# A change to a kernel

A Trainium2 kernel in raw Bass. Each change is traced through the code before it is run; then its result is given, and at the end why.

## The inputs

From the reference program:

~~~python
kernel_name = 'mk_sandwich_d1_jaxref_r8_5b6e8d'
~~~

The reference program's inputs, by name, type and shape:

~~~text
L0_attn_x: float32 [1, 2048, 128]
L0_attn_W_DQ: float32 [128, 32]
L0_attn_W_UQ: float32 [32, 128]
L0_attn_W_QR: float32 [32, 64]
L0_attn_W_DKV: float32 [128, 32]
L0_attn_W_UK: float32 [32, 128]
L0_attn_W_UV: float32 [32, 128]
L0_attn_W_KR: float32 [128, 4]
L0_attn_W_O: float32 [128, 128]
L0_ffn_w1_w: float32 [512, 128]
L0_ffn_w1_s: float32 [512]
L0_ffn_w2_w: float32 [512, 128]
L0_ffn_w2_s: float32 [512]
L0_ffn_h1_w: float32 [512, 512]
L0_ffn_h1_s: float32 [512]
L0_ffn_h2_w: float32 [512, 512]
L0_ffn_h2_s: float32 [512]
L0_ffn_w3_w: float32 [128, 512]
L0_ffn_w3_s: float32 [128]
~~~

## The kernel

This version passes the check below.

~~~python
from contextlib import ExitStack
import numpy as np
import concourse.bass as bass
from concourse import mybir
F32 = mybir.dt.float32
F32R = mybir.dt.float32r
BF16 = mybir.dt.bfloat16
ALU = mybir.AluOpType
ACT = mybir.ActivationFunctionType
S = 2048
D = 128
H, DH, DR = 16, 8, 4
DQK = DH + DR
LAT = 32
HID = 512
MB = HID // 128
TILE = 512
NT = S // TILE
NB = TILE // 128
KB = S // 128
NQ = H // 4
PARTS = 3
ROWS = PARTS * PARTS * DQK
VW = DH + 1
EPS = 1e-5
SCALE = 1.0 / float(np.sqrt(np.float32(DQK)))
HI = float(np.exp(80.0 * SCALE))
LO = float(np.exp(-80.0 * SCALE))
PBUF = 4
SLOTS = 3
def steps():
    out = []
    for t in range(NT):
        blocks = []
        for d in range(NB):
            blocks += [NB * t + d] + [t * d + n for n in range(t)] if DIAG_FIRST else [t * d + n for n in range(t)] + [NB * t + d]
        out += [(t, i, kb, max(0, kb - NB * t) * 128) for i, kb in enumerate(blocks)]
    return out
DIAG_FIRST = True
STEPS = steps()
NSTEP = len(STEPS)
KEYS_USED = [1 + max(s for s, (t, _, kb, _) in enumerate(STEPS) if t == NT - 1 and kb // NB == c) for c in range(NT)]
LAST = [NB * (t + 1) * (t + 2) // 2 for t in range(NT)]
EDGE = 7
EVACUATE, TURN, NORMALISE = 1, 3, 3
LAG = 2
SLOT = [h % SLOTS for h in range(2 * NSTEP)]
SLOT_USED = [max(u for u in range(h - 2 * NSTEP, h) if SLOT[u % (2 * NSTEP)] == SLOT[h]) + 1 for h in range(2 * NSTEP)]
LO_STEPS = (28, 30, 32)
LO_PIECES = len(LO_STEPS) * (NQ - 1)
LO_COLS = -(-(3 + 2 * MB) * HID // (LO_PIECES * 128)) * 128
LNB = 4
LN2_ORDER = [("att", 0), ("ffn", 0), ("att", 1), ("att", 2), ("ffn", 1), ("att", 3), ("ffn", 2), ("ffn", 3)]
LN2_NTH = {what: NT + n for n, what in enumerate(LN2_ORDER)}
LN2_SLOT = {what: (NT + n) % LNB for n, what in enumerate(LN2_ORDER)}
FFN_PLAN = [("h1", 1, 0), ("h1", 2, 0), ("h1", 3, 0), ("gate", 0, 1), ("up", 0, 1), ("gate", 1, 1), ("up", 1, 1), ("h2", 0, 0),
            ("gate", 2, 1), ("up", 2, 1), ("h2", 1, 0), ("gate", 3, 1), ("up", 3, 1), ("h2", 2, 0), ("h2", 3, 0),
            ("h1", 0, 1), ("down", 0, 0)]
FF_BANKS = 6
def ffn_counts():
    signals = {"mm": ("gate", "up", "h1", "h2", "down"), "act": ("gate", "h1", "h2", "down"), "dve": ("gate", "up"),
               "low": ("h1", "h2"), "u": ("up",)}
    at, total = {}, {}
    for kind, tiles in (("first", (1,)), ("mid", (0, 1)), ("last", (0,))):
        for name, stages in signals.items():
            n = 0
            for pos, (stage, m, tile) in enumerate(FFN_PLAN):
                if tile in tiles:
                    n += stage in stages
                    at[kind, name, pos] = n
            total[kind, name] = n
    return at, total
AT, TOTAL = ffn_counts()
def build(nc, x, wdown, wup, table, ident, mask, wo, w12, h12, w3, scales, out):
    with ExitStack() as ctx:
        def sb(name, shape, dt=F32, stack=ctx):
            return stack.enter_context(nc.sbuf_tensor(name, shape, dt))
        def sem(name):
            return ctx.enter_context(nc.semaphore(name))
        x_sb = sb("x_sb", [128, KB, D])
        attn = sb("attn", [128, KB, D])
        id_sb = sb("id_sb", [128, 128])
        wo_sb = sb("wo_sb", [128, D])
        sc_sb = sb("sc_sb", [128, 4 * MB + 1])
        w12h = sb("w12h", [128, 2, HID], F32R)
        h12h = sb("h12h", [128, 2, MB, HID], F32R)
        w3h = sb("w3h", [128, MB, D], F32R)
        w_lo = sb("w_lo", [128, LO_PIECES * LO_COLS], F32R)
        w12l = w_lo[:, 0:2 * HID].rearrange("p (g m) -> p g m", g=2)
        w3l = w_lo[:, 2 * HID:3 * HID].rearrange("p (k m) -> p k m", k=MB)
        h12l = w_lo[:, 3 * HID:11 * HID].rearrange("p (g k m) -> p g k m", g=2, k=MB)
        stat = sb("stat", [128, LNB, NB, 6])
        mv = sb("mv", [128, LNB, NB, 2])
        var_eps = sb("var_eps", [128, LNB, NB])
        rstd = sb("rstd", [128, LNB, NB])
        neg_half = sb("neg_half", [128, NB])
        lo_max = sb("lo_max", [128, LO_PIECES])
        lo_any = sb("lo_any", [128, 1])
        ones_col = sb("ones_col", [128, 1])
        lo_flag = sb("lo_flag", [1, 1])
        half_sc = sb("half_sc", [128, 2, MB])
        split = ExitStack()
        parts = [[sb(f"part{n}{b}", [128, PARTS, TILE], BF16, stack=split) for b in range(2)] for n in range(3)]
        resid = [[sb(f"resid{n}{b}", [128, TILE], stack=split) for b in range(2)] for n in range(3)]
        rope = [sb(f"rope{i}", [128, TILE], stack=split) for i in range(3)]
        split.close()
        x1 = sb("x1", [128, KB, D])
        yb = sb("yb", [128, 2, NB, D])
        attnT = sb("attnT", [128, TILE])
        xn2 = sb("xn2", [128, 2, NB, D])
        xTh = sb("xTh", [128, S], F32R)
        xTl = sb("xTl", [128, S], F32R)
        y_sb = sb("y_sb", [128, TILE])
        acc_sb = sb("acc_sb", [128, TILE])
        rcp = sb("rcp", [128, NB, 4])
        o_y = sb("o_y", [128, NB, D])
        att = ExitStack()
        w_raw = sb("w_raw", [128, 2 * MB * HID], stack=att)
        v_all = sb("v_all", [128, KB, NQ, 4 * VW], stack=att)
        v_quad = sb("v_quad", [128, KB, 4, VW], stack=att)
        k_st = sb("k_st", [ROWS, NT, 4 * TILE], BF16, stack=att)
        q_st = sb("q_st", [ROWS, NT, 4 * TILE], BF16, stack=att)
        msk = sb("msk", [128, 128], stack=att)
        zeros = sb("zeros", [128, NB * 4 * VW], stack=att)
        up_sb = sb("up_sb", [128, 512], F32R, stack=att)
        lo_rows = sb("lo_rows", [128, 1], stack=att)
        proj = ExitStack()
        wd_sb = sb("wd_sb", [128, 3 * 128], stack=proj)
        up_raw = sb("up_raw", [128, 512], stack=proj)
        xn = sb("xn", [128, KB, D], stack=proj)
        xnT = sb("xnT", [128, 2, TILE], stack=proj)
        tab = sb("tab", [128, NT, 2, TILE], stack=proj)
        up_hi = sb("up_hi", [128, 512], F32R, stack=proj)
        c_sb = [sb(f"c{i}_sb", [128, TILE], F32R, stack=proj) for i in range(2)]
        proj.close()
        p_sb = sb("p_sb", [128, PBUF, 4, TILE], stack=att)
        att.close()
        ffn = ExitStack()
        g_h = [sb(f"g{i}h", [128, MB, TILE], F32R, stack=ffn) for i in range(3)]
        g_l = [sb(f"g{i}l", [128, MB, TILE], F32R, stack=ffn) for i in range(3)]
        g_f = [sb(f"gf{i}", [128, TILE], stack=ffn) for i in range(4)]
        t_f = [sb(f"tf{i}", [128, TILE], stack=ffn) for i in range(2)]
        r_f = [sb(f"rf{i}", [128, TILE], stack=ffn) for i in range(2)]
        u_f = [sb(f"uf{i}", [128, TILE], stack=ffn) for i in range(2)]
        ffn.close()
        ps = ctx.enter_context(nc.psum_tensor("ps", [128, 8, TILE], F32))
        B_TR, B_C, B_RA, B_RB, B_QC, B_KC, B_V = 0, 1, 3, 4, 5, 6, 7
        B_ACC = 6
        B_MID = [7, 6, 6, 7]
        B_FLAG, B_XT, B_YT = 6, 6, 7
        qk_dram = [nc.dram_tensor(f"qk_parts{t}", [2, NQ, PARTS, DQK, 4, TILE], BF16).ap() for t in range(NT)]
        x_in = [sem(f"x_in{t}") for t in range(NT)]
        tab_in = [sem(f"tab_in{t}") for t in range(NT)]
        id_in = sem("id_in")
        wd_in = sem("wd_in")
        up_in = sem("up_in")
        late_in = sem("late_in")
        ffnw_in = [sem(f"ffnw_in{i}") for i in range(2)]
        up_split = sem("up_split")
        lo_rows_set = sem("lo_rows_set")
        ffnw_split = sem("ffnw_split")
        filled = sem("filled")
        stats_done = sem("stats_done")
        stats_seen = sem("stats_seen")
        mv_done = sem("mv_done")
        var_ready = sem("var_ready")
        rstd_ready = sem("rstd_ready")
        scales_ready = sem("scales_ready")
        xn_ready = sem("xn_ready")
        tr_done = sem("tr_done")
        xnT_ready = sem("xnT_ready")
        down_done = sem("down_done")
        c_hi = sem("c_hi")
        c_lo = sem("c_lo")
        up_done = sem("up_done")
        v_copied = sem("v_copied")
        rope_mul = sem("rope_mul")
        rope_done = sem("rope_done")
        part0 = [sem(f"part0_{n}") for n in range(3)]
        resid0 = [sem(f"resid0_{n}") for n in range(3)]
        part1 = [sem(f"part1_{n}") for n in range(3)]
        part2 = [sem(f"part2_{n}") for n in range(3)]
        parts_out = [sem(f"parts_out{t}") for t in range(NT)]
        k_in = [sem(f"k_in{t}") for t in range(NT)]
        q_in = [sem(f"q_in{t}") for t in range(NT)]
        v_in = sem("v_in")
        scores_done = sem("scores_done")
        exp_done = sem("exp_done")
        clip_done = sem("clip_done")
        pv_done = sem("pv_done")
        acc_zero = sem("acc_zero")
        acc_out = sem("acc_out")
        accT_done = sem("accT_done")
        rcp_done = sem("rcp_done")
        attn_done = sem("attn_done")
        lo_step = sem("lo_step")
        flag_mm = sem("flag_mm")
        flag_ready = sem("flag_ready")
        at_done = sem("at_done")
        attnT_ready = sem("attnT_ready")
        wo_done = sem("wo_done")
        y_copied = sem("y_copied")
        ln_sub = sem("ln_sub")
        ln_mul = sem("ln_mul")
        x1_ready = sem("x1_ready")
        xn2_sub = sem("xn2_sub")
        xn2_ready = sem("xn2_ready")
        t2_done = sem("t2_done")
        xTh_ready = sem("xTh_ready")
        xTl_ready = sem("xTl_ready")
        ff_mm = sem("ff_mm")
        ff_act = sem("ff_act")
        ff_dve = sem("ff_dve")
        g_low = sem("g_low")
        u_low = sem("u_low")
        uh_ready = sem("uh_ready")
        yT_done = sem("yT_done")
        o_ready = sem("o_ready")
        oy_copied = sem("oy_copied")
        o_out = sem("o_out")
        block = ctx.enter_context(nc.Block())
        DOWNS, UPS = 4, 5
        OUTS = 3 * PARTS
        FILLS = 6
        def run(extra, key):
            for what, *args in extra.get(key, []):
                what(*args)
        def run_between(extra, t, stage, m):
            if isinstance(t, int):
                run(extra, (t, stage, m))
        def ffn_tiles(eng, segment):
            segment(-1, "first", None)
            segment(0, "mid", "first")
            with eng.Fori(1, NT - 1) as t:
                segment(t, "mid", "mid")
            segment(NT - 1, "last", "mid")
        def products(kind):
            return [(pos, stage, m) for pos, (stage, m, _) in enumerate(FFN_PLAN) if (kind, "mm", pos) in AT]
        def base(name, t):
            return 0 if isinstance(t, int) and t < 0 else t * TOTAL["mid", name] + TOTAL["first", name]
        def done(name, t, kind, prev, pos, before=False):
            if not before:
                return base(name, t) + AT[kind, name, pos] if (kind, name, pos) in AT else None
            if prev is None or (prev, name, pos) not in AT:
                return None
            return base(name, t) - (TOTAL[prev, name] - AT[prev, name, pos])
        def gelu_buffer(pos):
            return [p for p, (stage, _, _) in enumerate(FFN_PLAN) if stage in ("h1", "h2")].index(pos) % len(g_f)
        def earlier(stages, pos, step, n_all):
            order = [p for p, (stage, _, _) in enumerate(FFN_PLAN) if stage in stages]
            i = order.index(pos) - step
            return order[i % n_all], i < 0
        def wait(eng, semaphore, value):
            if not isinstance(value, int) or value > 0:
                eng.wait_ge(semaphore, value)
        def quads(eng, step, tail):
            for s in range(EDGE):
                step(0, s)
            with eng.Fori(0, NQ - 1) as q:
                for s in range(EDGE, NSTEP):
                    step(q, s)
                for s in range(EDGE):
                    step(q + 1, s)
            for s in range(EDGE, NSTEP):
                step(NQ - 1, s)
            tail()
        @block.sync
        def _(sp):
            x_t = x.rearrange("o (t n p) d -> t p (o n) d", t=NT, p=128)
            def load_x(t):
                sp.dma_start(x_sb[:, NB * t:NB * (t + 1), :], x_t[t]).then_inc(x_in[t], 16)
            def load_table(t):
                sp.dma_start(tab[:, t, :, :], table[:, :, t * TILE:(t + 1) * TILE].rearrange("g p n -> p g n")).then_inc(tab_in[t], 16)
            load_x(0)
            sp.dma_start(id_sb[:], ident).then_inc(id_in, 16)
            sp.dma_start(wd_sb[:], wdown).then_inc(wd_in, 16)
            sp.dma_start(up_raw[:], wup).then_inc(up_in, 16)
            load_x(1)
            load_table(0)
            load_x(2)
            load_x(3)
            for t in range(1, NT):
                load_table(t)
            sp.dma_start(msk[:], mask).then_inc(late_in, 16)
            sp.dma_start(wo_sb[:], wo).then_inc(late_in, 16)
            sp.dma_start(sc_sb[:], scales).then_inc(late_in, 16)
            def load_q(quad, t):
                src = qk_dram[t][0, bass.ds(quad, 1)].rearrange("o i d h n -> (o i d) (h n)")
                sp.dma_start(q_st[:, t, :], src.unsqueeze(1).to_broadcast([PARTS * DQK, PARTS, 4 * TILE])).then_inc(q_in[t], 16)
            def load_k(quad, t):
                for i in range(PARTS):
                    src = qk_dram[t][1, bass.ds(quad, 1)].rearrange("o j d h n -> (o d) j (h n)")
                    sp.dma_start(k_st[i * PARTS * DQK:(i + 1) * PARTS * DQK, t, :], src).then_inc(k_in[t], 16)
            def load_first(t):
                sp.wait_ge(parts_out[t], 16 * OUTS)
                load_k(0, t)
                load_q(0, t)
            def store_part(t, n, i):
                sp.wait_ge((part0, part1, part2)[i][n], t + 1)
                if n < 2:
                    dst = qk_dram[t][n, :, i, 0:DH]
                else:
                    dst = qk_dram[t][:, :, i, DH:DQK].rearrange("x q d h n -> (x q) d h n")
                sp.dma_start(dst.rearrange("q d h n -> q (d h) n"), parts[n][t % 2][:, i, :]).then_inc(parts_out[t], 16)
            for t in range(NT):
                for n, i in ((0, 0), (1, 0), (0, 1), (1, 1), (2, 0), (0, 2), (1, 2), (2, 1), (2, 2)):
                    store_part(t, n, i)
                if t > 0:
                    load_first(t - 1)
            load_first(NT - 1)
            sp.dma_start(w_raw[:, 0:2 * HID].rearrange("p (g m) -> p g m", g=2), w12.rearrange("g p m -> p g m")).then_inc(ffnw_in[0], 16)
            sp.dma_start(w_raw[:, 2 * HID:2 * HID + MB * D].rearrange("p (k m) -> p k m", k=MB),
                         w3.rearrange("(k p) m -> p k m", p=128)).then_inc(ffnw_in[0], 16)
            sp.wait_ge(ffnw_split, 4)
            sp.dma_start(w_raw[:, :].rearrange("p (g k m) -> p g k m", g=2, k=MB),
                         h12.rearrange("g (k p) m -> p g k m", p=128)).then_inc(ffnw_in[1], 16)
            with sp.Fori(0, NQ - 1) as q:
                for t in range(NT - 1):
                    sp.wait_ge(scores_done, q * (2 * NSTEP) + 2 * LAST[t])
                    load_q(q + 1, t)
                for c in range(NT):
                    sp.wait_ge(scores_done, q * (2 * NSTEP) + 2 * KEYS_USED[c])
                    load_k(q + 1, c)
                load_q(q + 1, NT - 1)
            out_t = out.rearrange("o (n p) d -> p (o n) d", p=128)
            def store(t):
                sp.dma_start(out_t[:, bass.ds(t * NB, NB), :], x1[:, bass.ds(t * NB, NB), :]).then_inc(o_out, 16)
            with sp.Fori(0, NT - 1) as t:
                sp.wait_ge(o_ready, t + 2)
                store(t)
            sp.wait_ge(o_ready, NT + 1)
            store(NT - 1)
            sp.wait_ge(o_out, 16 * NT)
        @block.gpsimd
        def _(pool):
            pool.memset(neg_half[:], -0.5).then_inc(filled, 1)
            pool.memset(v_all[:], 1.0).then_inc(filled, 1)
            pool.memset(zeros[:], 0.0).then_inc(filled, 1)
            pool.memset(ones_col[:], 1.0).then_inc(filled, 1)
            pool.memset(w_lo[:, 11 * HID:].bitcast(F32), 0.0).then_inc(filled, 1)
            pool.wait_ge(filled, 5)
            def inverse_root(nth, slot):
                pool.wait_ge(var_ready, nth + 1)
                pool.tensor_tensor(rstd[:, slot, :], var_eps[:, slot, :], neg_half[:], ALU.pow).then_inc(rstd_ready, 1)
            def last_part(n, t):
                pool.wait_ge(part1[n], t + 1)
                pool.tensor_tensor(parts[n][t % 2][:, 2, :], resid[n][t % 2][:], parts[n][t % 2][:, 1, :],
                                   ALU.subtract).then_inc(part2[n], 1)
            inverse_root(0, 0)
            inverse_root(1, 1)
            pool.wait_ge(up_split, 1)
            pool.tensor_tensor(up_sb[:], up_raw[:], up_hi[:].bitcast(F32), ALU.subtract).then_inc(up_split, 1)
            inverse_root(2, 2)
            inverse_root(3, 3)
            for t in range(NT):
                pool.wait_ge(rope_mul, t + 1)
                wait(pool, resid0[2], t)
                pool.tensor_tensor(rope[2][:], rope[0][:], rope[1][:], ALU.add).then_inc(rope_done, 1)
                for n in range(3):
                    last_part(n, t)
            def v_stage(quad, c):
                return pool.tensor_tensor(v_quad[:, NB * c:NB * (c + 1), :, :].rearrange("p k h v -> p k (h v)"),
                                          v_all[:, NB * c:NB * (c + 1), bass.ds(quad, 1), :].rearrange("p k o v -> p k (o v)"),
                                          zeros[:].rearrange("p (k v) -> p k v", k=NB), ALU.add)
            pool.wait_ge(v_copied, NT)
            for c in range(NT):
                v_stage(0, c).then_inc(v_in, 1)
            raw12 = w_raw[:, 0:2 * HID].rearrange("p (g m) -> p g m", g=2)
            raw3 = w_raw[:, 2 * HID:2 * HID + MB * D].rearrange("p (k m) -> p k m", k=MB)
            rawh = w_raw[:, :].rearrange("p (g k m) -> p g k m", g=2, k=MB)
            pool.wait_ge(ffnw_in[0], 32)
            def hi(dst, src):
                flat = zeros[:, 0:1]
                for _ in range(len(src.shape) - 2):
                    flat = flat.unsqueeze(1)
                pool.tensor_tensor(dst, src, flat.to_broadcast(src.shape), ALU.add).then_inc(ffnw_split, 1)
            hi(w12h[:], raw12)
            hi(w3h[:], raw3)
            pool.wait_ge(ffnw_split, 2)
            pool.tensor_tensor(w12l, raw12, w12h[:].bitcast(F32), ALU.subtract).then_inc(ffnw_split, 1)
            pool.tensor_tensor(w3l, raw3, w3h[:].bitcast(F32), ALU.subtract).then_inc(ffnw_split, 1)
            pool.wait_ge(ffnw_in[1], 16)
            hi(h12h[:], rawh)
            pool.wait_ge(ffnw_split, 5)
            pool.tensor_tensor(h12l, rawh, h12h[:].bitcast(F32), ALU.subtract).then_inc(ffnw_split, 1)
            with pool.Fori(0, NQ - 1) as q:
                for c in range(NT):
                    pool.wait_ge(pv_done, q * NSTEP + KEYS_USED[c])
                    v_stage(q + 1, c).then_inc(v_in, 1)
            def normalised_add(dst, res, src, y, slot, nth, ready):
                pool.tensor_tensor(y, src, mv[:, slot, :, 0:1].to_broadcast([128, NB, D]), ALU.subtract).then_inc(ln_sub, 1)
                pool.wait_ge(ln_sub, nth + 1)
                pool.tensor_tensor(y, y, rstd[:, slot, :].unsqueeze(2).to_broadcast([128, NB, D]), ALU.mult).then_inc(ln_mul, 1)
                pool.wait_ge(ln_mul, nth + 1)
                pool.tensor_tensor(dst, res, y, ALU.add).then_inc(ready, 1)
            def root(what):
                inverse_root(LN2_NTH[what], LN2_SLOT[what])
            def make_x1(t):
                y, blocks = yb[:, t % 2, :, :], slice(NB * t, NB * (t + 1))
                pool.wait_ge(rstd_ready, LN2_NTH["att", t] + 1)
                normalised_add(x1[:, blocks, :], x_sb[:, blocks, :], y, y, LN2_SLOT["att", t], t, x1_ready)
            def make_xn2(t):
                what = ("ffn", t)
                root(what)
                slot, y, src = LN2_SLOT[what], xn2[:, t % 2, :, :], x1[:, NB * t:NB * (t + 1), :]
                pool.wait_ge(rstd_ready, LN2_NTH[what] + 1)
                wait(pool, t2_done, t - 1)
                pool.tensor_tensor(y, src, mv[:, slot, :, 0:1].to_broadcast([128, NB, D]), ALU.subtract).then_inc(xn2_sub, 1)
                pool.wait_ge(xn2_sub, t + 1)
                pool.tensor_tensor(y, y, rstd[:, slot, :].unsqueeze(2).to_broadcast([128, NB, D]), ALU.mult).then_inc(xn2_ready, 1)
            root(("att", 0))
            make_x1(0)
            make_xn2(0)
            root(("att", 1))
            make_x1(1)
            root(("att", 2))
            make_x1(2)
            pool.sem_inc(o_ready, 1)
            between = {(-1, 3): [(make_xn2, 1), (root, ("att", 3)), (make_x1, 3), (root, ("ffn", 2)), (root, ("ffn", 3))]}
            def gpsimd_segment(t, kind, prev):
                if prev == "mid":
                    inverse_root(t + (3 * NT - 1), 0)
                    pool.wait_ge(rstd_ready, t + 3 * NT)
                    pool.wait_ge(oy_copied, t)
                    o = x1[:, bass.ds((t - 1) * NB, NB), :]
                    normalised_add(o, o, o_y[:], o_y[:], 0, t + (NT - 1), o_ready)
                for pos, stage, m in products(kind):
                    if stage == "up":
                        pool.wait_ge(uh_ready, done("u", t, kind, prev, pos))
                        pool.tensor_tensor(g_l[0][:, m, :], u_f[m % 2][:], g_h[0][:, m, :].bitcast(F32), ALU.subtract).then_inc(u_low, 1)
                        if isinstance(t, int):
                            run(between, (t, m))
            ffn_tiles(pool, gpsimd_segment)
            inverse_root(4 * NT - 1, 0)
        @block.scalar
        def _(act):
            def rope_part(n, t):
                if n == 0:
                    act.wait_ge(rope_done, t + 1)
                    act.activation(parts[2][t % 2][:, 0, :], rope[2][:], ACT.Copy).then_inc(part0[2], 1)
                else:
                    second_part(2, t)
            def second_part(n, t):
                act.wait_ge(resid0[n], t + 1)
                act.activation(parts[n][t % 2][:, 1, :], resid[n][t % 2][:], ACT.Copy).then_inc(part1[n], 1)
            def copy_xnT(t):
                act.wait_ge(tr_done, t + 1)
                wait(act, down_done, DOWNS * (t - 1))
                act.activation(xnT[:, t % 2, :], ps[:, B_TR, :], ACT.Copy).then_inc(xnT_ready, 1)
            act.wait_ge(up_in, 16)
            act.wait_ge(lo_rows_set, 2)
            act.activation(up_hi[:], up_raw[:], ACT.Copy, scale=lo_rows[:]).then_inc(up_split, 1)
            copy_xnT(0)
            for t in range(NT):
                for i in range(2):
                    act.wait_ge(down_done, DOWNS * t + i + 1)
                    wait(act, up_done, UPS * t)
                    act.activation(c_sb[i][:], ps[:, B_C + i, :], ACT.Copy).then_inc(c_hi, 1)
                    if t > 0:
                        rope_part(i, t - 1)
                if t + 1 < NT:
                    copy_xnT(t + 1)
                if t > 1:
                    act.wait_ge(parts_out[t - 2], 16 * OUTS)
                for n in range(2):
                    act.wait_ge(up_done, UPS * t + (1, 4)[n])
                    act.activation(parts[n][t % 2][:, 0, :], ps[:, (B_QC, B_KC)[n], :], ACT.Copy).then_inc(part0[n], 1)
                act.wait_ge(up_done, UPS * t + 5)
                act.wait_ge(filled, 2)
                act.activation(v_all[:, NB * t:NB * (t + 1), :, :].rearrange("p n q (h v) -> p n (q h) v", v=VW)[:, :, :, 0:DH],
                               ps[:, B_V, :].rearrange("p (n h v) -> p n h v", n=NB, v=DH), ACT.Copy).then_inc(v_copied, 1)
                for n in range(2):
                    second_part(n, t)
            rope_part(0, NT - 1)
            rope_part(1, NT - 1)
            act.wait_ge(rope_mul, NT)
            act.wait_ge(up_done, UPS * NT)
            def exps(q, s):
                t, nth, kb, c0 = STEPS[s]
                wait(act, pv_done, q * NSTEP + (s - PBUF + 1))
                for half in range(2):
                    h = 2 * s + half
                    act.wait_ge(scores_done, q * (2 * NSTEP) + (h + 1))
                    slot = 2 * SLOT[h]
                    act.activation(p_sb[:, s % PBUF, 2 * half:2 * half + 2, c0:], ps[:, slot:slot + 2, c0:],
                                   ACT.Exp, scale=SCALE).then_inc(exp_done, 1)
            quads(act, exps, lambda: None)
            def evacuate_last():
                act.wait_ge(pv_done, NQ * NSTEP)
                act.wait_ge(accT_done, NQ * NT - 1)
                act.activation(acc_sb[:], ps[:, B_ACC + (NT - 1) % 2, :], ACT.Copy).then_inc(acc_out, 1)
            def ffn_input_hi(t):
                act.wait_ge(t2_done, t + 1)
                act.activation(xTh[:, t * TILE:(t + 1) * TILE], ps[:, B_XT, :], ACT.Copy).then_inc(xTh_ready, 1)
            def copy_attnT(t):
                act.wait_ge(at_done, t + 1)
                act.wait_ge(wo_done, t)
                act.activation(attnT[:], ps[:, B_MID[t], :], ACT.Copy).then_inc(attnT_ready, 1)
            between = {(-1, "gate", 0): [(evacuate_last,)], (-1, "gate", 3): [(copy_attnT, NT - 1)], (0, "h1", 1): [(ffn_input_hi, 1)]}
            act.wait_ge(scales_ready, 1)
            def scalar_segment(t, kind, prev):
                for pos, stage, m in products(kind):
                    if stage == "up":
                        continue
                    act.wait_ge(ff_mm, done("mm", t, kind, prev, pos))
                    bank = ps[:, pos % FF_BANKS, :]
                    if stage == "gate":
                        other, before = earlier(("gate",), pos, 2, MB)
                        used = done("dve", t, kind, prev, other, before)
                        if used is not None:
                            act.wait_ge(ff_dve, used)
                        act.activation(t_f[m % 2][:], bank, ACT.Tanh, scale=half_sc[:, 0, m:m + 1]).then_inc(ff_act, 1)
                    elif stage == "down":
                        if not isinstance(t, int) or t > 0:
                            act.wait_ge(yT_done, t)
                        act.activation(y_sb[:], bank, ACT.Copy, scale=sc_sb[:, 4 * MB:4 * MB + 1]).then_inc(ff_act, 1)
                    else:
                        k, gen = {"h1": (2, 1), "h2": (3, 2)}[stage]
                        other, before = earlier(("h1", "h2"), pos, len(g_f), 2 * MB)
                        used = done("low", t, kind, prev, other, before)
                        if used is not None:
                            act.wait_ge(g_low, used)
                        scale = sc_sb[:, k * MB + m:k * MB + m + 1]
                        act.activation(g_f[gelu_buffer(pos)][:], bank, ACT.Gelu, scale=scale)
                        act.activation(g_h[gen][:, m, :], bank, ACT.Gelu, scale=scale).then_inc(ff_act, 1)
                    run_between(between, t, stage, m)
            ffn_tiles(act, scalar_segment)
        @block.vector
        def _(dve):
            def stats(src, nth, slot):
                for n in range(NB):
                    i = dve.bn_stats(stat[:, slot, n, :], src(n))
                i.then_inc(stats_done, 1)
                dve.wait_ge(stats_done, nth + 1)
                if not isinstance(nth, int):
                    dve.sem_inc(stats_seen, 1)
                for n in range(NB):
                    i = dve.bn_aggr(mv[:, slot, n, :], stat[:, slot, n, :])
                i.then_inc(mv_done, 1)
                dve.wait_ge(mv_done, nth + 1)
                dve.tensor_scalar(var_eps[:, slot, :], mv[:, slot, :, 1], EPS, None, ALU.add).then_inc(var_ready, 1)
            def apply_x(dst, src, nth, slot):
                dve.wait_ge(rstd_ready, nth + 1)
                for n in range(NB):
                    i = dve.tensor_scalar(dst(n), src(n), mv[:, slot, n, 0:1], rstd[:, slot, n:n + 1], ALU.subtract, ALU.mult)
                return i
            def stats_x(t):
                dve.wait_ge(x_in[t], 16)
                stats(lambda n: x_sb[:, NB * t + n, :], t, t)
            def norm_x(t):
                apply_x(lambda n: xn[:, NB * t + n, :], lambda n: x_sb[:, NB * t + n, :], t, t).then_inc(xn_ready, 1)
            def residual(n, t):
                dve.wait_ge(part0[n], t + 1)
                wait(dve, part2[n], t - 1)
                src = ps[:, (B_QC, B_KC)[n], :] if n < 2 else rope[2][:]
                dve.tensor_tensor(resid[n][t % 2][:], src, parts[n][t % 2][:, 0, :], ALU.subtract).then_inc(resid0[n], 1)
            dve.memset(lo_rows[:], 0.0).then_inc(lo_rows_set, 1)
            dve.wait_ge(lo_rows_set, 1)
            for g in (1, 3):
                i = dve.memset(lo_rows[32 * g:32 * g + 32, :], 1.0)
            i.then_inc(lo_rows_set, 1)
            stats_x(0)
            stats_x(1)
            norm_x(0)
            norm_x(1)
            stats_x(2)
            stats_x(3)
            for t in range(NT):
                for i in range(2):
                    dve.wait_ge(c_hi, t * 2 + i + 1)
                    dve.tensor_tensor(c_sb[i][64:128, :], ps[64:128, B_C + i, :], c_sb[i][64:128, :].bitcast(F32),
                                      ALU.subtract).then_inc(c_lo, 1)
                if t > 0:
                    residual(2, t - 1)
                dve.wait_ge(tab_in[t], 16)
                dve.wait_ge(down_done, DOWNS * t + 4)
                dve.wait_ge(up_done, UPS * t + 3)
                wait(dve, rope_done, t)
                dve.tensor_tensor(rope[0][:], ps[:, B_RA, :], tab[:, t, 0, :], ALU.mult)
                dve.tensor_tensor(rope[1][:], ps[:, B_RB, :], tab[:, t, 1, :], ALU.mult).then_inc(rope_mul, 1)
                residual(0, t)
                residual(1, t)
                if t + 2 < NT:
                    norm_x(t + 2)
            dve.wait_ge(resid0[1], NT)
            dve.memset(ps[:, B_ACC, :], 0.0).then_inc(acc_zero, 1)
            residual(2, NT - 1)
            dve.wait_ge(v_copied, NT)
            dve.memset(ps[:, B_ACC + 1, :], 0.0).then_inc(acc_zero, 1)
            dve.wait_ge(late_in, 48)
            dve.tensor_scalar(half_sc[:, 0, :], sc_sb[:, 0:MB], 0.5, None, ALU.mult)
            dve.scalar_tensor_tensor(half_sc[:, 1, :], sc_sb[:, 0:MB], 0.5, sc_sb[:, MB:2 * MB], ALU.mult, ALU.mult).then_inc(scales_ready, 1)
            def clip(q, s, half):
                t, nth, kb, c0 = STEPS[s]
                dve.wait_ge(exp_done, q * (2 * NSTEP) + (2 * s + half + 1))
                p = p_sb[:, s % PBUF, 2 * half:2 * half + 2, :]
                if kb < NB * t:
                    i = dve.tensor_scalar(p, p, LO, HI, ALU.max, ALU.min)
                else:
                    d = p[:, :, c0:c0 + 128]
                    i = dve.scalar_tensor_tensor(d, d, LO, msk[:].unsqueeze(1).to_broadcast([128, 2, 128]), ALU.max, ALU.min)
                    if c0 + 128 < TILE:
                        r = p[:, :, c0 + 128:]
                        i = dve.tensor_scalar(r, r, LO, HI, ALU.max, ALU.min)
                i.then_inc(clip_done, 1)
            def evacuate(q, t):
                dve.wait_ge(pv_done, q * NSTEP + LAST[t])
                wait(dve, accT_done, q * NT + t)
                dve.tensor_copy(acc_sb[:], ps[:, B_ACC + t % 2, :]).then_inc(acc_out, 1)
            def normalise(q, t):
                dve.wait_ge(accT_done, q * NT + (t + 1))
                bank = ps[:, B_ACC + t % 2, :].rearrange("p (n h v) -> p n h v", n=NB, h=4)
                dve.reciprocal(rcp[:], bank[:, :, :, DH]).then_inc(rcp_done, 1)
                dve.wait_ge(rcp_done, q * NT + (t + 1))
                dst = attn[:, NB * t:NB * (t + 1), bass.ds(q * (4 * DH), 4 * DH)].rearrange("p n (h v) -> p n h v", h=4)
                dve.tensor_tensor(dst, bank[:, :, :, 0:DH], rcp[:].unsqueeze(3).to_broadcast([128, NB, 4, DH]), ALU.mult).then_inc(attn_done, 1)
            def largest_lo(q, i):
                dve.wait_ge(ffnw_split, 6)
                n = q * len(LO_STEPS) + i
                dve.tensor_reduce(lo_max[:, bass.ds(n, 1)], w_lo[:, bass.ds(n * LO_COLS, LO_COLS)].bitcast(F32), mybir.AxisListType.X,
                                  ALU.max, apply_absolute_value=True).then_inc(lo_step, 1)
            def all_lo():
                dve.wait_ge(lo_step, LO_PIECES)
                dve.tensor_reduce(lo_any[:], lo_max[:], mybir.AxisListType.X, ALU.max).then_inc(lo_step, 1)
            def any_lo():
                dve.wait_ge(lo_step, LO_PIECES + 1)
                dve.tensor_scalar(lo_any[:], lo_any[:], 0.0, None, ALU.is_gt).then_inc(lo_step, 1)
            def copy_attnT(t):
                dve.wait_ge(at_done, t + 1)
                wait(dve, wo_done, t)
                dve.tensor_copy(attnT[:], ps[:, B_MID[t], :]).then_inc(attnT_ready, 1)
            def take_y(t):
                dve.wait_ge(wo_done, t + 1)
                wait(dve, x1_ready, t - 1)
                dve.tensor_copy(yb[:, t % 2, :, :].rearrange("p n d -> p (n d)"), ps[:, B_MID[t], :]).then_inc(y_copied, 1)
            def stats_att(t):
                dve.wait_ge(y_copied, t + 1)
                stats(lambda n: yb[:, t % 2, n, :], LN2_NTH["att", t], LN2_SLOT["att", t])
            def stats_ffn(t):
                dve.wait_ge(x1_ready, t + 1)
                stats(lambda n: x1[:, t * NB + n, :], LN2_NTH["ffn", t], LN2_SLOT["ffn", t])
            def norm_ffn(t):
                wait(dve, t2_done, t - 1)
                apply_x(lambda n: xn2[:, t % 2, n, :], lambda n: x1[:, t * NB + n, :], LN2_NTH["ffn", t], LN2_SLOT["ffn", t]).then_inc(xn2_ready, 1)
            def ffn_input(t):
                cols = slice(t * TILE, (t + 1) * TILE)
                dve.wait_ge(t2_done, t + 1)
                if t != 1:
                    dve.tensor_copy(xTh[:, cols], ps[:, B_XT, :]).then_inc(xTh_ready, 1)
                dve.wait_ge(xTh_ready, t + 1)
                dve.tensor_tensor(xTl[:, cols], ps[:, B_XT, :], xTh[:, cols].bitcast(F32), ALU.subtract).then_inc(xTl_ready, 1)
            def copy_flag():
                dve.wait_ge(flag_mm, 1)
                dve.tensor_copy(lo_flag[:], ps[0:1, B_FLAG, 0:1]).then_inc(flag_ready, 1)
            vector_extra = {
                (1, 3): [(all_lo,)], (1, 4): [(any_lo,)], (1, 6): [(copy_flag,)], (2, 4): [(copy_attnT, 0)], (2, 6): [(take_y, 0)],
(3, 0): [(stats_att, 0)], (3, 4): [(copy_attnT, 1)], (3, 5): [(stats_ffn, 0)],(3, 6): [(take_y, 1)], (3, 7): [(stats_att, 1)], (3, 9): [(ffn_input, 0)], (3, 11): [(copy_attnT, 2)],(3, 13): [(take_y, 2)], (3, 14): [(stats_att, 2)]}
            def vector_step(q, s):
                t, nth, kb, c0 = STEPS[s]
                for half in range(2):
                    clip(q, s, half)
                if isinstance(q, int) and q == NQ - 1:
                    run(vector_extra, (t, nth))
                elif s in LO_STEPS:
                    largest_lo(q, LO_STEPS.index(s))
                prev = isinstance(q, int) and q == 0
                if s == EVACUATE and not prev:
                    evacuate(q - 1, NT - 1)
                if s == NORMALISE and not prev:
                    normalise(q - 1, NT - 1)
                if t > 0 and nth == EVACUATE:
                    evacuate(q, t - 1)
                if t > 0 and nth == NORMALISE:
                    normalise(q, t - 1)
            quads(dve, vector_step, lambda: None)
            between = {
                (-1, "up", 2): [(normalise, NQ - 1, NT - 1)], (-1, "up", 3): [(stats_ffn, 1)], (-1, "h1", 0): [(take_y, 3), (stats_att, 3)],
                (0, "h1", 1): [(ffn_input, 1)], (0, "h1", 2): [(stats_ffn, 2)], (0, "h1", 3): [(stats_ffn, 3)], (0, "up", 1): [(norm_ffn, 2)],
                (0, "h2", 2): [(ffn_input, 2)], (0, "h2", 3): [(norm_ffn, 3)], (0, "down", 0): [(ffn_input, 3)]}
            def output_stats(t):
                dve.wait_ge(yT_done, t + 1)
                dve.wait_ge(o_ready, t + 1)
                if not isinstance(t, int) or t < NT - 1:
                    dve.tensor_copy(o_y[:].rearrange("p n d -> p (n d)"), ps[:, B_YT, :]).then_inc(oy_copied, 1)
                stats(lambda n: ps[:, B_YT, n * D:(n + 1) * D], t + 3 * NT, 0)
            def vector_segment(t, kind, prev):
                for pos, stage, m in products(kind):
                    bank = ps[:, pos % FF_BANKS, :]
                    if stage == "gate":
                        dve.wait_ge(ff_act, done("act", t, kind, prev, pos))
                        dve.scalar_tensor_tensor(r_f[m % 2][:], t_f[m % 2][:], 1.0, bank, ALU.add, ALU.mult).then_inc(ff_dve, 1)
                    elif stage == "up":
                        dve.wait_ge(ff_mm, done("mm", t, kind, prev, pos))
                        dve.wait_ge(ff_dve, done("dve", t, kind, prev, pos - 1))
                        other, before = earlier(("up",), pos, 2, MB)
                        used = done("u", t, kind, prev, other, before)
                        if used is not None:
                            dve.wait_ge(u_low, used)
                        dve.scalar_tensor_tensor(u_f[m % 2][:], bank, half_sc[:, 1, m:m + 1], r_f[m % 2][:], ALU.mult, ALU.mult).then_inc(ff_dve, 1)
                        dve.wait_ge(ff_dve, done("dve", t, kind, prev, pos))
                        dve.tensor_copy(g_h[0][:, m, :], u_f[m % 2][:]).then_inc(uh_ready, 1)
                    elif stage in ("h1", "h2"):
                        gen = {"h1": 1, "h2": 2}[stage]
                        dve.wait_ge(ff_act, done("act", t, kind, prev, pos))
                        dve.tensor_tensor(g_l[gen][:, m, :], g_f[gelu_buffer(pos)][:], g_h[gen][:, m, :].bitcast(F32),
                                          ALU.subtract).then_inc(g_low, 1)
                    run_between(between, t, stage, m)
                    if pos == 0 and prev == "mid":
                        output_stats(t - 1)
            ffn_tiles(dve, vector_segment)
            output_stats(NT - 1)
            last = slice(NB * (NT - 1), NB * NT)
            apply_x(lambda n: o_y[:, n, :], lambda n: ps[:, B_YT, n * D:(n + 1) * D], 4 * NT - 1, 0).then_inc(ln_mul, 1)
            dve.wait_ge(ln_mul, 2 * NT)
            dve.tensor_tensor(x1[:, last, :], x1[:, last, :], o_y[:], ALU.add).then_inc(o_ready, 1)
        @block.tensor
        def _(pe):
            def transpose4(bank, src):
                for n in range(NB):
                    i = pe.transpose(ps[:, bank, n * 128:(n + 1) * 128], src(n), id_sb[:])
                return i
            def turn_x(t):
                pe.wait_ge(xn_ready, t + 1)
                wait(pe, xnT_ready, t)
                transpose4(B_TR, lambda n: xn[:, NB * t + n, :]).then_inc(tr_done, 1)
            pe.wait_ge(id_in, 16)
            turn_x(0)
            pe.wait_ge(wd_in, 16)
            for t in range(NT):
                pe.wait_ge(xnT_ready, t + 1)
                wait(pe, c_lo, t * 2)
                for i in range(2):
                    pe.matmul(ps[:, B_C + i, :], wd_sb[:, i * 128:(i + 1) * 128], xnT[:, t % 2, :], start=True, stop=True).then_inc(down_done, 1)
                wait(pe, rope_mul, t)
                for i in range(2):
                    pe.matmul(ps[64:128, B_RA + i, :], wd_sb[:, 256 + i * 64:256 + (i + 1) * 64], xnT[:, t % 2, :],
                              start=True, stop=True).then_inc(down_done, 1)
                if t + 1 < NT:
                    turn_x(t + 1)
                pe.wait_ge(up_split, 2)
                pe.wait_ge(c_lo, t * 2 + 1)
                wait(pe, resid0[0], t)
                pe.matmul(ps[:, B_QC, :], up_sb[:, 0:128], c_sb[0][:], start=True, stop=True).then_inc(up_done, 1)
                for i in range(2):
                    pe.matmul(ps[0:64, B_RA + i, :], up_sb[:, 128 + i * 64:128 + (i + 1) * 64], c_sb[0][:],
                              start=True, stop=True).then_inc(up_done, 1)
                pe.wait_ge(c_lo, t * 2 + 2)
                wait(pe, resid0[1], t)
                pe.matmul(ps[:, B_KC, :], up_sb[:, 256:384], c_sb[1][:], start=True, stop=True).then_inc(up_done, 1)
                wait(pe, v_copied, t)
                for n in range(NB):
                    i = pe.matmul(ps[:, B_V, n * 128:(n + 1) * 128], c_sb[1][:, n * 128:(n + 1) * 128], up_sb[:, 384:512], start=True, stop=True)
                i.then_inc(up_done, 1)
            def scores(q, h):
                s, half = h // 2, h % 2
                t, nth, kb, c0 = STEPS[s]
                if nth == 0 and half == 0:
                    pe.wait_ge(q_in[t], (q + 1) * 16)
                if kb == NB * t and half == 0:
                    pe.wait_ge(k_in[t], (q + 1) * (16 * PARTS))
                wait(pe, exp_done, q * (2 * NSTEP) + SLOT_USED[h])
                for j in range(2):
                    head = (2 * half + j) * TILE
                    key = head + (kb % NB) * 128
                    i = pe.matmul(ps[:, 2 * SLOT[h] + j, c0:], k_st[:, kb // NB, key:key + 128],
                                  q_st[:, t, head + c0:head + TILE], start=True, stop=True)
                i.then_inc(scores_done, 1)
            def weigh(q, s):
                t, nth, kb, c0 = STEPS[s]
                if isinstance(q, int) and q == 0 and nth == 0 and t < 2:
                    pe.wait_ge(acc_zero, t + 1)
                pe.wait_ge(clip_done, q * (2 * NSTEP) + (2 * s + 2))
                if kb == NB * t:
                    pe.wait_ge(v_in, q * NT + (t + 1))
                if nth == 0:
                    wait(pe, attn_done, q * NT + (t - 1))
                    if isinstance(q, int) and q == NQ - 1 and t > 1:
                        pe.wait_ge(*{2: (flag_ready, 1), 3: (y_copied, 1)}[t])
                for j in range(4):
                    i = pe.matmul(ps[32 * j:32 * j + VW, B_ACC + t % 2, c0:], v_quad[:, kb, j, :], p_sb[:, s % PBUF, j, c0:],
                                  start=(nth == 0), stop=(nth == NB * (t + 1) - 1))
                i.then_inc(pv_done, 1)
            def turn(q, t):
                pe.wait_ge(acc_out, q * NT + (t + 1))
                transpose4(B_ACC + t % 2, lambda n: acc_sb[:, n * 128:(n + 1) * 128]).then_inc(accT_done, 1)
            def turn_attn(t):
                pe.wait_ge(attn_done, (NQ - 1) * NT + (2, 3, 3, 4)[t])
                transpose4(B_MID[t], lambda n: attn[:, t * NB + n, :]).then_inc(at_done, 1)
            def project(t):
                pe.wait_ge(late_in, 48)
                pe.wait_ge(attnT_ready, t + 1)
                for n in range(NB):
                    i = pe.matmul(ps[:, B_MID[t], n * D:(n + 1) * D], attnT[:, n * 128:(n + 1) * 128], wo_sb[:], start=True, stop=True)
                i.then_inc(wo_done, 1)
            def turn_x1(t, bank_free):
                pe.wait_ge(*bank_free)
                pe.wait_ge(xn2_ready, t + 1)
                transpose4(B_XT, lambda n: xn2[:, t % 2, n, :]).then_inc(t2_done, 1)
            def flag_sum():
                pe.wait_ge(lo_step, LO_PIECES + 2)
                pe.wait_ge(attn_done, (NQ - 1) * NT + 1)
                pe.matmul(ps[0:1, B_FLAG, 0:1], lo_any[:], ones_col[:], start=True, stop=True).then_inc(flag_mm, 1)
            def then(semaphore, value, what, *args):
                pe.wait_ge(semaphore, value)
                what(*args)
            tensor_extra = {
                (1, 6): [(flag_sum,)], (2, 4): [(turn_attn, 0)], (2, 6): [(project, 0)],(3, 4): [(turn_attn, 1)], (3, 6): [(project, 1)],
                (3, 9): [(turn_x1, 0, (y_copied, 2))], (3, 11): [(then, xTl_ready, 1, turn_attn, 2)], (3, 13): [(project, 2)]}
            def tensor_step(q, s):
                first = isinstance(q, int) and q == 0
                scores(q, 2 * s)
                scores(q, 2 * s + 1)
                if s >= LAG:
                    weigh(q, s - LAG)
                elif not first:
                    weigh(q - 1, NSTEP + s - LAG)
                t, nth, _, _ = STEPS[s]
                if s == TURN and not first:
                    turn(q - 1, NT - 1)
                if t > 0 and nth == TURN:
                    turn(q, t - 1)
                if isinstance(q, int) and q == NQ - 1:
                    run(tensor_extra, (t, nth))
            def tensor_tail():
                for s in range(NSTEP - LAG, NSTEP):
                    weigh(NQ - 1, s)
            pe.wait_ge(xnT_ready, NT)
            pe.wait_ge(c_lo, 2 * NT)
            pe.wait_ge(rope_mul, NT)
            pe.wait_ge(resid0[0], NT)
            quads(pe, tensor_step, tensor_tail)
            def product(bank, terms, with_lo):
                n, last = 0, (4 if with_lo else 2) * len(terms) - 1
                for ready, wh, wl, ah, al in terms:
                    if ready is not None:
                        pe.wait_ge(*ready)
                    for w, v in ((wh, ah), (wh, al), (wl, ah), (wl, al))[:4 if with_lo else 2]:
                        i = pe.matmul(ps[:, bank, :], w, v, start=(n == 0), stop=(n == last))
                        n += 1
                i.then_inc(ff_mm, 1)
            between = {
                (-1, "up", 1): [(turn, NQ - 1, NT - 1)], (-1, "up", 3): [(turn_attn, 3)], (-1, "h1", 0): [(project, 3)],
                (0, "h1", 1): [(turn_x1, 1, (y_copied, 3))],
                (0, "h2", 2): [(turn_x1, 2, (xTl_ready, 2))], (0, "down", 0): [(turn_x1, 3, (xTl_ready, 3))]}
            def turn_output(t):
                last = isinstance(t, int) and t == NT - 1
                pe.wait_ge(ff_act, base("act", t) + TOTAL["last" if last else "mid", "act"])
                pe.wait_ge(mv_done, t + 3 * NT)
                transpose4(B_YT, lambda n: y_sb[:, n * 128:(n + 1) * 128]).then_inc(yT_done, 1)
            def tensor_segment(with_lo):
                def segment(t, kind, prev):
                    for pos, stage, m in products(kind):
                        bank = pos % FF_BANKS
                        here = [p for p, _, _ in products(kind) if p < pos and p % FF_BANKS == bank]
                        there = [p for p, _, _ in products(prev) if p % FF_BANKS == bank]
                        if here or there:
                            p = (here or there)[-1]
                            name = "dve" if FFN_PLAN[p][0] in ("gate", "up") else "act"
                            pe.wait_ge({"dve": ff_dve, "act": ff_act}[name], done(name, t, kind, prev, p, not here))
                        else:
                            used = [h for h in range(2 * NSTEP) if SLOT[h] == bank // 2][-1]
                            pe.wait_ge(exp_done, (NQ - 1) * (2 * NSTEP) + (used + 1))
                        cols = slice(m * 128, (m + 1) * 128)
                        low = base("low", t)
                        if stage in ("gate", "up"):
                            g = ("gate", "up").index(stage)
                            tok = bass.ds((t + 1) * TILE, TILE)
                            pe.wait_ge(xTl_ready, t + 2)
                            terms = [(None, w12h[:, g, cols], w12l[:, g, cols], xTh[:, tok], xTl[:, tok])]
                        elif stage == "h1":
                            terms = [((u_low, base("u", t) + (k + 1)) if m == 0 else None, h12h[:, 0, k, cols], h12l[:, 0, k, cols],
                                      g_h[0][:, k, :], g_l[0][:, k, :]) for k in range(MB)]
                        elif stage == "h2":
                            terms = [((g_low, low + k) if m == 0 else None, h12h[:, 1, k, cols], h12l[:, 1, k, cols],
                                      g_h[1][:, k, :], g_l[1][:, k, :]) for k in range(MB)]
                        else:
                            h2 = [p for p, (s, _, _) in enumerate(FFN_PLAN) if s == "h2"]
                            terms = [((g_low, low + AT[kind, "low", h2[k]]), w3h[:, k, :], w3l[:, k, :],
                                      g_h[2][:, k, :], g_l[2][:, k, :]) for k in range(MB)]
                        product(bank, terms, with_lo)
                        run_between(between, t, stage, m)
                        if pos == 0 and prev == "mid":
                            turn_output(t - 1)
                return segment
            pe.wait_ge(flag_ready, 1)
            flag = pe.value_load(lo_flag[0:1, 0:1].bitcast(mybir.dt.int32))
            with pe.If(flag != 0):
                ffn_tiles(pe, tensor_segment(True))
                turn_output(NT - 1)
            with pe.Else():
                ffn_tiles(pe, tensor_segment(False))
                turn_output(NT - 1)
def kernel(L0_attn_x, L0_attn_W_DQ, L0_attn_W_UQ, L0_attn_W_QR, L0_attn_W_DKV, L0_attn_W_UK, L0_attn_W_UV,
           L0_attn_W_KR, L0_attn_W_O, L0_ffn_w1_w, L0_ffn_w1_s, L0_ffn_w2_w, L0_ffn_w2_s, L0_ffn_h1_w, L0_ffn_h1_s,
           L0_ffn_h2_w, L0_ffn_h2_s, L0_ffn_w3_w, L0_ffn_w3_s):
    import concourse.bacc as bacc
    from concourse.bass_utils import run_bass_kernel_spmd
    a = np.asarray
    content = np.arange(H * DH).reshape(NQ, 4, DH).transpose(0, 2, 1).reshape(-1)
    rope = np.arange(H * DR).reshape(NQ, 4, DR).transpose(0, 2, 1).reshape(-1)
    dim = rope % DR
    uq, qr, uk, kr = a(L0_attn_W_UQ), a(L0_attn_W_QR), a(L0_attn_W_UK), a(L0_attn_W_KR)
    wup = np.concatenate([uq[:, content], qr[:, rope], qr[:, rope ^ 1], uk[:, content], a(L0_attn_W_UV)], axis=1)
    inv = np.float32(10000.0) ** (-np.arange(0, DR, 2, dtype=np.float32) / np.float32(DR))
    angle = (np.arange(S, dtype=np.float32)[:, None] * inv).T.astype(np.float64)
    cos = np.repeat(np.cos(angle), 2, axis=0)
    sin = np.repeat(np.sin(angle), 2, axis=0) * np.array([-1.0, 1.0, -1.0, 1.0])[:, None]
    arrays = {
        "x": a(L0_attn_x),
        "wdown": np.concatenate([np.tile(a(L0_attn_W_DQ), (1, 4)), np.tile(a(L0_attn_W_DKV), (1, 4)), kr[:, dim], kr[:, dim ^ 1]], axis=1),
        "wup": np.tile(wup, (4, 1)),
        "table": np.stack([np.tile(cos[dim], (2, 1)), np.tile(sin[dim], (2, 1))]).astype(np.float32),
        "ident": np.eye(128, dtype=np.float32),
        "mask": np.where(np.arange(128)[None, :] >= np.arange(128)[:, None], np.float32(HI), np.float32(0)),
        "wo": a(L0_attn_W_O),
        "w12": np.stack([a(L0_ffn_w1_w).T, a(L0_ffn_w2_w).T]),
        "h12": np.stack([a(L0_ffn_h1_w).T, a(L0_ffn_h2_w).T]),
        "w3": a(L0_ffn_w3_w).T,
"scales": np.concatenate([a(v).reshape(-1, 128) for v in (L0_ffn_w1_s, L0_ffn_w2_s, L0_ffn_h1_s, L0_ffn_h2_s, L0_ffn_w3_s)]).T,
    }
    nc = bacc.Bacc("TRN2", target_bir_lowering=False, num_devices=1)
    ins, args = {}, {}
    for name, v in arrays.items():
        v = np.ascontiguousarray(v)
        ins["in_" + name] = v
        args[name] = nc.dram_tensor("in_" + name, v.shape, F32, kind="ExternalInput").ap()
    args["out"] = nc.dram_tensor("out", (1, S, D), F32, kind="ExternalOutput").ap()
    build(nc, **args)
    r = run_bass_kernel_spmd(nc, [ins], core_ids=[0])
    return r.results[0]["out"]
~~~

## The check

Each version is built for the chip and then run in the instruction-level simulator with its race detector on. The run must end, and the outputs must be finite and agree with the reference within bounds. A version can fail by a data race, a semaphore race, a deadlock, NaN or inf, wrong values, a read of memory that it has not written, or a refusal by the build. The simulator fills memory that was never written with NaN and refuses most reads of bytes that still belong to an earlier tile.

## Change 1, to the kernel above

~~~diff
--- before.py
+++ after.py
@@ -654,7 +654,7 @@
                 dve.tensor_copy(lo_flag[:], ps[0:1, B_FLAG, 0:1]).then_inc(flag_ready, 1)
             vector_extra = {
                 (1, 3): [(all_lo,)], (1, 4): [(any_lo,)], (1, 6): [(copy_flag,)], (2, 4): [(copy_attnT, 0)], (2, 6): [(take_y, 0)],
-(3, 0): [(stats_att, 0)], (3, 4): [(copy_attnT, 1)], (3, 5): [(stats_ffn, 0)],(3, 6): [(take_y, 1)], (3, 7): [(stats_att, 1)], (3, 9): [(ffn_input, 0)], (3, 11): [(copy_attnT, 2)],(3, 13): [(take_y, 2)], (3, 14): [(stats_att, 2)]}
+(3, 1): [(stats_att, 0)], (3, 3): [(copy_attnT, 1)], (3, 5): [(stats_ffn, 0)],(3, 6): [(take_y, 1)], (3, 7): [(stats_att, 1)], (3, 8): [(ffn_input, 0)], (3, 10): [(copy_attnT, 2)],(3, 12): [(take_y, 2)], (3, 13): [(stats_att, 2)]}
             def vector_step(q, s):
                 t, nth, kb, c0 = STEPS[s]
                 for half in range(2):
~~~

### Trace

1. The diff has one hunk, in `vector_extra`. `(stats_att, 0)` moves from (3,0) to (3,1), `(copy_attnT, 1)` from (3,4) to (3,3), `(ffn_input, 0)` from (3,9) to (3,8), `(copy_attnT, 2)` from (3,11) to (3,10), `(take_y, 2)` from (3,13) to (3,12), and `(stats_att, 2)` from (3,14) to (3,13). They touch `stat`, `mv`, `var_eps`, `attnT`, `xTh`, `xTl`, `yb`, PSUM banks 6 and 7, and the semaphores `at_done`, `attnT_ready`, `t2_done`, `xTh_ready`, `xTl_ready`, `wo_done`, `x1_ready`, `y_copied`, `stats_done`, `mv_done` and `var_ready`. Entries (3,5), (3,6) and (3,7) stay, and `tensor_extra` is unchanged.

2. Step numbering. Tile t has NB*(t+1) blocks: 4, 8, 12, 16, so NSTEP = 40. Tile 3 starts at s = 24, hence (3,1) is s=25, (3,3) is s=27 and (3,13) is s=37. All exceed EDGE = 7, so they fall in `step(NQ - 1, s)` with integer q = 3, and the extras do run.

3. `stats_att(0)` at s=25. It does `dve.wait_ge(y_copied, 1)`, met by `take_y(0)` at (2,6) on the same queue. Its remaining waits are on `stats_done` and `mv_done`, raised by its own instructions. It precedes `evacuate(3, 2)` of the same step and needs nothing from it. Its order against `(stats_ffn, 0)` at (3,5) is kept, so nth 4 still comes before nth 5. Harmless.

4. `copy_attnT(1)` at s=27. Can the tensor queue supply `at_done`? The function begins `dve.wait_ge(at_done, t + 1)`, value 2. `at_done` is raised once by `turn_attn(0)` at (2,4), and next by `turn_attn(1)` at (3,4), s=28. Reaching s=28 on the tensor queue needs:
- `scores(3, 56)` and `scores(3, 57)`, with exponentials of halves 53 and 54. Half 54 belongs to s=27, whose `exps` waits for pv_done 120+24, from `weigh` of s=23. That is available.
- `weigh(3, 26)`, which waits for `clip_done` of s=26. It was raised before the vector queue reached s=27.
- `turn(3, 2)` at s=27, which waits for `acc_out` from `evacuate(3, 2)` at s=25. Also raised.

So the tensor queue does reach `turn_attn(1)`.

5. What does `turn_attn(1)` wait for? The line is `pe.wait_ge(attn_done, (NQ - 1) * NT + (2, 3, 3, 4)[t])`, which is 12 + 3 = 15 for t=1. `attn_done` rises by one per `normalise`. Quads 0 to 2 give 12, the last of them at s=3 of quad 3. `normalise(3, 0)` at (1,3) gives 13 and `normalise(3, 1)` at (2,3) gives 14. The fifteenth is `normalise(3, 2)`, issued by `if t > 0 and nth == NORMALISE` with NORMALISE = 3, at (3,3), s=27.

6. Which comes first within s=27 on the vector queue? `vector_step` issues the two `clip` calls, then `run(vector_extra, (t, nth))`, and only afterwards `normalise(q, t - 1)`. So `copy_attnT(1)` stands ahead of `normalise(3, 2)`. The Vector engine's queue is in order, as the Trainium skill's page on VectorE scalar operands and state says, and the `wait_ge` blocks what follows it. The cycle is:
- vector: waits for at_done 2, before it issues `normalise(3, 2)`;
- tensor: waits for attn_done 15, before it raises at_done to 2.

No other engine increments either semaphore: `.then_inc(attn_done, 1)` appears only in `normalise`, and `.then_inc(at_done, 1)` only in `turn_attn`. In the old position, (3,4), the normalisation of (3,3) was already issued. The scalar engine then stops too, once its `exps` lacks `pv_done`.

7. `ffn_input(0)` at s=32, were it reached. It waits for t2_done 1, from `turn_x1(0)` at (3,9) on the tensor queue. That needs y_copied 2 from `take_y(1)` at (3,6) and `xn2_ready` from the gpsimd queue after `stats_ffn(0)` at (3,5). `weigh(3, 31)` there needs the clips of s=31. Everything lies earlier on the vector queue, so no cycle arises.

8. `copy_attnT(2)` at s=34 waits for at_done 3. `turn_attn(2)` at (3,11) needs xTl_ready 1, now from s=32, and attn_done 15. `weigh(3, 33)` needs earlier clips, and `scores(3, 71)` needs exp half 68 of s=34, which is not behind the vector wait. This one closes. `take_y(2)` at s=36 pairs with `project(2)` at (3,13), whose `weigh(3, 35)` has its clips and whose attnT_ready 3 comes from s=34. `stats_att(2)` at s=37 follows its own `y_copied`.

9. Weighing. Five of the six moves find their producers ahead of them. The move of `copy_attnT(1)` to (3,3) places a wait before the instruction it depends on indirectly, and this holds on every schedule because both queues are in order. No moved access before s=27 loses its ordering, so no race is expected first. The forecast is a deadlock between the vector and tensor queues in the last quad, at tile 3 block 3.

Verdict before the run: it deadlocks (chance of passing: 2 in 100).

### Result

The version deadlocked.

~~~text
DeadlockException: Deadlock detected!
simulate(): machine quiescent with 53 timeline(s) still parked — deadlock:
  core 0 I-1186: parked on SemWait { wait: SyncWait { sync_type: semaphore, id: 159, ant_name: Some("scores_done"), wait_mode: sem_ge_imm, wait_value: Some(299), wait_reg: None }, receive_overhead_ns: 8 }
  core 0 I-2235: parked on SemWait { wait: SyncWait { sync_type: semaphore, id: 171, ant_name: Some("at_done"), wait_mode: sem_ge_imm, wait_value: Some(2), wait_reg: None }, receive_overhead_ns: 11 }
  core 0 I-372: parked on SemWait { wait: SyncWait { sync_type: semaphore, id: 121, ant_name: Some("var_ready"), wait_mode: sem_ge_imm, wait_value: Some(6), wait_reg: None }, receive_overhead_ns: 35 }
  core 0 I-3826: parked on SemWait { wait: SyncWait { sync_type: semaphore, id: 167, ant_name: Some("attn_done"), wait_mode: sem_ge_imm, wait_value: Some(15), wait_reg: None }, receive_overhead_ns: 29 }
[cut]
~~~

## Trying a fix

Step 6 found this fault. I-2235, parked on `at_done` 2, matches `copy_attnT(1)` at (3,3). I-372 is parked on `attn_done` 15, or on `var_ready` 6, by line: the `attn_done` line's instruction number is beyond those needed here. That line matches `turn_attn(1)`, awaiting `normalise(3, 2)`.

~~~diff
--- before.py
+++ after.py
@@ -655,5 +655,5 @@
             vector_extra = {
                 (1, 3): [(all_lo,)], (1, 4): [(any_lo,)], (1, 6): [(copy_flag,)], (2, 4): [(copy_attnT, 0)], (2, 6): [(take_y, 0)],
-(3, 1): [(stats_att, 0)], (3, 3): [(copy_attnT, 1)], (3, 5): [(stats_ffn, 0)],(3, 6): [(take_y, 1)], (3, 7): [(stats_att, 1)], (3, 8): [(ffn_input, 0)], (3, 10): [(copy_attnT, 2)],(3, 12): [(take_y, 2)], (3, 13): [(stats_att, 2)]}
+(3, 1): [(stats_att, 0)], (3, 4): [(copy_attnT, 1)], (3, 5): [(stats_ffn, 0)],(3, 6): [(take_y, 1)], (3, 7): [(stats_att, 1)], (3, 8): [(ffn_input, 0)], (3, 10): [(copy_attnT, 2)],(3, 12): [(take_y, 2)], (3, 13): [(stats_att, 2)]}
             def vector_step(q, s):
                 t, nth, kb, c0 = STEPS[s]
~~~

At (3,4) `copy_attnT(1)` follows `normalise(3, 2)` of (3,3), so `attn_done` reaches 15 and `turn_attn(1)` can raise `at_done` to 2. The remaining risk is the three moved waits at (3,8), (3,10) and (3,12), each one step ahead of its tensor producer. Those tensor steps need only clips of the step before the wait and exponentials free of it, so they close. Semaphore order is unchanged. Chance of passing: 95 in 100.

The patched version passed the check.

The pass confirms that the `copy_attnT, 1` placement was the fault and that the other five moves complete together. It cures the fault, with no chip run, and gives up one of six moves. Running the extras after `normalise(q, t - 1)` is an untried alternative. The try misreads "I-372": it has `var_ready` 6, and I-3826 has `attn_done` 15. Its "need only clips" is false too: `turn_attn(2)` also needs `xTl_ready` 1.

## Why change 1 failed

A wait may stand on an in-order queue only after every instruction of that queue from which its count derives. The rule comes from the code's program order and the Trainium skill's page on PSUM, where VectorE queues are strict FIFO. Before the change, placement at (3, 4) put `normalise(3, 2)` first. The cycle does not depend on timing, so a chip would hang too; it was not run there.

The trace in hindsight. The forecast of a deadlock was right, and steps 5 and 6 decided it.

Step 6 is false in one side remark, "once its `exps` lacks `pv_done`". At s=29 `exps` needs pv_done 120 + 26 = 146, which `weigh(3, 25)`, issued at s=27, supplies. It parks on `scores_done` 299, as I-1186 shows, because the tensor queue never issues the scores of s=29. Step 1 is false in naming PSUM bank 7: with `B_MID = [7, 6, 6, 7]` and `B_XT` = 6, the moved `copy_attnT` 1 and 2, `take_y` 2 and `ffn_input` 0 read bank 6 alone, and the two moved `stats_att` calls read `yb`. The verdict does not rest on either remark.

The first run stopped before the moves of steps 7 and 8. The patched version keeps them and passed, which bears out that they close, though no run tested one of them alone.

To carry over. When a wait is moved earlier among hooks on an in-order engine queue, follow its producer's own waits back to the last increment. Check that this increment is issued before the hook, including the order of hook and regular work inside the same step.
